# A change to a kernel

A Trainium2 kernel in raw Bass. Each change is traced through the code before it is run; then its result is given, and at the end why.

## The reference

~~~python
import numpy as np
import jax
import jax.numpy as jnp
def _softmax(x, axis=-1):
    return jax.nn.softmax(x, axis=axis)
def _gelu(x):
    return jax.nn.gelu(x, approximate=True)
def _silu(x):
    return jax.nn.silu(x)
def _sigmoid(x):
    return jax.nn.sigmoid(x)
def _layernorm(x, axis=-1, eps=1e-05):
    m = jnp.mean(x, axis=axis, keepdims=True)
    v = jnp.var(x, axis=axis, keepdims=True)
    return (x - m) / jnp.sqrt(v + eps)
def _scatter_add(tgt, idx, src, axis=0):
    return tgt.at[idx].add(src)
def _segment_sum(src, seg, n):
    return jax.ops.segment_sum(src, seg, n)
kernel_name = 'mk_xattn_ffn_d1_seqx_r4_490dae'
def setup_inputs(seed: int=0):
    np.random.seed(seed)
    _w = jnp.asarray
    def _rec_inputs():
        import jax
        import jax.numpy as jnp
        _rk = jax.random.key(seed)
        x = 7.22e-05 + 1 * jax.random.normal(jax.random.fold_in(_rk, 1), (2, 1024, 256), jnp.float32)
        _lenS = 1024 - jax.random.randint(jax.random.fold_in(_rk, 7), (2,), 0, max(1, 1024 // 4) + 1, jnp.int32)
        _lenS2 = 77 - jax.random.randint(jax.random.fold_in(_rk, 8), (2,), 0, max(1, 77 // 4) + 1, jnp.int32)
        _ctx_1024P = jax.random.normal(jax.random.fold_in(_rk, 11), (2, 16, 256), jnp.float32)
        _ctx_1024c = jax.random.dirichlet(jax.random.fold_in(_rk, 511), 0.3 * jnp.ones((16,), jnp.float32), (2, 77))
        _ctx_1024t = jnp.einsum('bsk,bkd->bsd', _ctx_1024c, _ctx_1024P)
        _ctx_1024t = _ctx_1024t * jax.lax.rsqrt(jnp.mean(jnp.square(_ctx_1024t)) + 1e-12) * 0.953939
        ctx_1024 = 0.000227908 + 0.99994 * (_ctx_1024t + 0.3 * jax.random.normal(jax.random.fold_in(_rk, 611), (2, 77, 256), jnp.float32))
        return (x, ctx_1024)
    x, ctx_1024 = _rec_inputs()
    def _L0_xattn_setup():
        import jax, jax.numpy as jnp
        import numpy as np
        EMBED_DIM = 256
        N_HEAD = 16
        HEAD_DIM = EMBED_DIM // N_HEAD
        key = jax.random.key(seed)
        k1, k2, k3, k4, k5, k6 = jax.random.split(key, 6)
        B, T, MEM = (4, 512, 64)
        x = jax.random.normal(k1, (B, T, EMBED_DIM), dtype=jnp.float32)
        ext_mem = jax.random.normal(k2, (B, MEM, EMBED_DIM), dtype=jnp.float32)
        W_attn = jax.random.normal(k3, (EMBED_DIM, 3 * EMBED_DIM), dtype=jnp.float32) / np.sqrt(EMBED_DIM)
        b_attn = jax.random.normal(k4, (3 * EMBED_DIM,), dtype=jnp.float32) * 0.02
        W_proj = jax.random.normal(k5, (EMBED_DIM, EMBED_DIM), dtype=jnp.float32) / np.sqrt(EMBED_DIM)
        b_proj = jax.random.normal(k6, (EMBED_DIM,), dtype=jnp.float32) * 0.02
        return {'x': x, 'ext_mem': ext_mem, 'W_attn': W_attn, 'b_attn': b_attn, 'W_proj': W_proj, 'b_proj': b_proj}
    _L0_xattn_all = _L0_xattn_setup()
    _L0_xattn_in = {k: v for k, v in _L0_xattn_all.items() if k in ('W_attn', 'b_attn', 'W_proj', 'b_proj')}
    del _L0_xattn_all
    def _L0_ffn_setup():
        import jax, jax.numpy as jnp
        import numpy as np
        EPS = 1e-06
        LN_EPS = 1e-05
        def _absmean_core(W):
            gamma = jnp.mean(jnp.abs(W)) + EPS
            Ws = W / gamma
            Wq = jnp.sign(Ws) * jnp.minimum(jnp.round(jnp.abs(Ws)), 1.0)
            return (Wq, gamma)
        @jax.custom_vjp
        def absmean(W):
            return _absmean_core(W)[0]
        def _absmean_fwd(W):
            Wq, gamma = _absmean_core(W)
            return (Wq, gamma)
        def _absmean_bwd(gamma, g):
            return (g / gamma,)
        absmean.defvjp(_absmean_fwd, _absmean_bwd)
        def layernorm(x, w, b, eps=LN_EPS):
            mu = jnp.mean(x, axis=-1, keepdims=True)
            var = jnp.mean((x - mu) ** 2, axis=-1, keepdims=True)
            return (x - mu) * jax.lax.rsqrt(var + eps) * w + b
        key = jax.random.key(seed)
        k1, k2, k3 = jax.random.split(key, 3)
        d, h = (256, 1024)
        B, T = (8, 512)
        return {'x': jax.random.normal(k1, (B, T, d), jnp.float32), 'W_fc': jax.random.normal(k2, (h, d), jnp.float32), 'ln_w': jnp.ones((h,), jnp.float32), 'ln_b': jnp.zeros((h,), jnp.float32), 'W_proj': jax.random.normal(k3, (d, h), jnp.float32)}
    _L0_ffn_all = _L0_ffn_setup()
    _L0_ffn_in = {k: v for k, v in _L0_ffn_all.items() if k in ('W_fc', 'ln_w', 'ln_b', 'W_proj')}
    del _L0_ffn_all
    return {'x': x, 'ctx_1024': ctx_1024, 'L0_xattn_W_attn': _L0_xattn_in['W_attn'], 'L0_xattn_b_attn': _L0_xattn_in['b_attn'], 'L0_xattn_W_proj': _L0_xattn_in['W_proj'], 'L0_xattn_b_proj': _L0_xattn_in['b_proj'], 'L0_ffn_W_fc': _L0_ffn_in['W_fc'], 'L0_ffn_ln_w': _L0_ffn_in['ln_w'], 'L0_ffn_ln_b': _L0_ffn_in['ln_b'], 'L0_ffn_W_proj': _L0_ffn_in['W_proj']}
def reference(x, ctx_1024, L0_xattn_W_attn, L0_xattn_b_attn, L0_xattn_W_proj, L0_xattn_b_proj, L0_ffn_W_fc, L0_ffn_ln_w, L0_ffn_ln_b, L0_ffn_W_proj):
    import jax
    import jax.numpy as jnp
    def _L0_xattn_ref(x, ext_mem, W_attn, b_attn, W_proj, b_proj):
        import jax, jax.numpy as jnp
        import numpy as np
        EMBED_DIM = 256
        N_HEAD = 16
        HEAD_DIM = EMBED_DIM // N_HEAD
        B, T, C = x.shape
        qkv = x @ W_attn + b_attn
        q, k, v = jnp.split(qkv, 3, axis=2)
        to_heads = lambda t: t.reshape(B, -1, N_HEAD, HEAD_DIM).transpose(0, 2, 1, 3)
        q, k, v = (to_heads(q), to_heads(k), to_heads(v))
        mem_k = to_heads(ext_mem)
        k = jnp.concatenate([mem_k, k], axis=2)
        v = jnp.concatenate([mem_k, v], axis=2)
        mem_len = k.shape[2] - T
        att = jnp.einsum('bhtd,bhsd->bhts', q, k) * (1.0 / np.sqrt(HEAD_DIM))
        causal = jnp.tril(jnp.ones((T, T), dtype=bool))
        full_mask = jnp.concatenate([jnp.ones((T, mem_len), dtype=bool), causal], axis=1)
        att = jnp.where(full_mask[None, None], att, -jnp.inf)
        att = jax.nn.softmax(att, axis=-1)
        y = jnp.einsum('bhts,bhsd->bhtd', att, v)
        y = y.transpose(0, 2, 1, 3).reshape(B, T, C)
        return y @ W_proj + b_proj
    def _L0_ffn_ref(x, W_fc, ln_w, ln_b, W_proj):
        import jax, jax.numpy as jnp
        import numpy as np
        EPS = 1e-06
        LN_EPS = 1e-05
        def _absmean_core(W):
            gamma = jnp.mean(jnp.abs(W)) + EPS
            Ws = W / gamma
            Wq = jnp.sign(Ws) * jnp.minimum(jnp.round(jnp.abs(Ws)), 1.0)
            return (Wq, gamma)
        @jax.custom_vjp
        def absmean(W):
            return _absmean_core(W)[0]
        def _absmean_fwd(W):
            Wq, gamma = _absmean_core(W)
            return (Wq, gamma)
        def _absmean_bwd(gamma, g):
            return (g / gamma,)
        absmean.defvjp(_absmean_fwd, _absmean_bwd)
        def layernorm(x, w, b, eps=LN_EPS):
            mu = jnp.mean(x, axis=-1, keepdims=True)
            var = jnp.mean((x - mu) ** 2, axis=-1, keepdims=True)
            return (x - mu) * jax.lax.rsqrt(var + eps) * w + b
        h = jnp.einsum('btd,hd->bth', x, absmean(W_fc))
        h = jax.nn.gelu(h, approximate=False)
        h = layernorm(h, ln_w, ln_b)
        return jnp.einsum('bth,dh->btd', h, absmean(W_proj))
    x = x + _L0_xattn_ref(_layernorm(x, axis=-1), ctx_1024, L0_xattn_W_attn, L0_xattn_b_attn, L0_xattn_W_proj, L0_xattn_b_proj)
    x = x + _L0_ffn_ref(_layernorm(x, axis=-1), L0_ffn_W_fc, L0_ffn_ln_w, L0_ffn_ln_b, L0_ffn_W_proj)
    return x
_drawn_inputs = setup_inputs
def setup_inputs(seed=0):
    import zlib
    import numpy as np
    out = dict(_drawn_inputs(seed))
    spreads = {'L0_ffn_ln_w': (1.0, 0.2), 'L0_ffn_ln_b': (0.0, 0.1)}
    factors = {'L0_xattn_b_attn': 3.191}
    for name, (base, spread) in spreads.items():
        noise = np.random.default_rng([zlib.crc32(name.encode()), seed]).standard_normal(out[name].shape)
        drawn = base * np.exp(spread * noise) if base else spread * noise
        out[name] = jnp.asarray(drawn.astype(out[name].dtype))
    for name, factor in factors.items():
        out[name] = (out[name] * factor).astype(out[name].dtype)
    return out
~~~

## The kernel

This version passes the check below. Parts that the changes do not touch are left out, as marked.

~~~python
from contextlib import ExitStack
import concourse.bass as bass
from concourse import mybir
F32 = mybir.dt.float32
BF16 = mybir.dt.bfloat16
F16 = mybir.dt.float16
ALU = mybir.AluOpType
ACT = mybir.ActivationFunctionType
AX = mybir.AxisListType
B, T, D = 2, 1024, 256
MEM = 77
NH, HD = 16, 16
H = 1024
P = 128
KD = D // P
HG = 4
GB = NH // HG
# ... lines 18 to 22 left out
CH = 512
NC = B * T // CH
CB = T // CH
TT = CH // P
HJ = H // P
LN_EPS = 1e-5
# ... lines 29 to 32 left out
KR = len(PAIRS) * HD
KM = KR + 3
# ... lines 35 to 41 left out
NS = len(STEPS)
# ... lines 43 to 64 left out
PRIME, DMA_PRIME = 1, 16
PB = 4
LAG = 2
def build(nc, x, ctx_in, w_attn, b_attn, w_proj, b_proj, w_fc, ln_w, ln_b, w_out, out):
# ... lines 69 to 78 left out
    with ExitStack() as es:
        def sb(name, shape, dt=F32):
            return es.enter_context(nc.sbuf_tensor(name, shape, dt))
        def sem(name):
            return es.enter_context(nc.semaphore(name))
        def sems(name, n):
            return [sem(f"{name}{i}") for i in range(n)]
        ps = es.enter_context(nc.psum_tensor("ps", [P, 8, CH], F32))
        ident = sb("ident", [P, P])
        identh = sb("identh", [P, P], BF16)
        identt = sb("identt", [P, P], F16)
        ones = sb("ones", [P, P])
        mean_w = sb("mean_w", [P, P])
        nhalf = sb("nhalf", [P, TT])
        wqkv = sb("wqkv", [P, KD, 3 * D])
        wpr = sb("wpr", [P, KD, D])
# ... lines 95 to 100 left out
        w2 = sb("w2", [P, HJ, D + 2])
        c1 = sb("c1", [P, D])
# ... lines 103 to 124 left out
        lnb_wide = stq_m[1][:, :, :].rearrange("p h s -> p (h s)")[:, 0:2 * HJ * P].bitcast(F32)
        lnb_wide = lnb_wide.rearrange("p (j m) -> p j m", m=P)
        x_a = [sb(f"x_a{i}", [P, TT, D]) for i in range(2)]
        xn = sb("xn", [P, TT, D])
        xnT = sb("xnT", [P, KD, CH])
        stats = sb("stats", [P, TT, 6])
        mv = sb("mv", [P, TT, 2])
# ... lines 132 to 134 left out
        resid = [sb(f"resid{i}", [P, CH]) for i in range(2)]
        vtile = [sb(f"vtile{i}", [P, NH, 2 * HD]) for i in range(2)]
        vctx = sb("vctx", [MEM, B, NH, 2 * HD])
# ... lines 138 to 144 stand in the diff
            words = a * b // (1 if dt == F32 else 2)
            v = v[:, first:first + words]
            return (v if dt == F32 else v.bitcast(dt)).rearrange("p (a b) -> p a b", b=b)
        yraw = room(stq_m[0], 0, (GB, CH))
        yn = room(stq_m[1], 0, (TT, D))
        ynT = room(stq_m[1], TT * D, (KD, CH))
        xb = room(stk_m[0], 0, (TT, D))
        x2 = room(stk_m[0], TT * D, (TT, D))
        x2c = room(stk_m[1], 0, (TT, D))
        o_t = room(stk_m[1], TT * D, (TT, D))
        hi = room(stq_e[1], 0, (KD, CH), F16)
        lo = room(stq_e[1], KD * CH // 2, (KD, CH), F16)
        g_lo = stk_e[0][:, :, :].rearrange("p h s -> p (h s)")[:, 0:HJ * CH].bitcast(F32)
        g_hi = stq_e[0][:, :, :].rearrange("p h s -> p (h s)")[:, 0:HJ * CH].bitcast(F32)
        gel = [(g_lo if j < HJ // 2 else g_hi)[:, (j % (HJ // 2)) * CH:(j % (HJ // 2) + 1) * CH] for j in range(HJ)]
        sq = probs
        tern_a = probs[0][:, :, :].rearrange("p h t -> p (h t)").bitcast(F16)[:, 0:HJ * D]
        tern_b = probs[1][:, :, :].rearrange("p h t -> p (h t)").bitcast(F16)
        tern_fcv = tern_b[:, 0:HJ * D].rearrange("p (j d) -> p j d", d=D)
# ... lines 164 to 174 stand in the diff
        w2_ready, cc_full, cc_read = sem("w2_ready"), sem("cc_full"), sem("cc_read")
        ctx_full, ctx_p1, ctx_p2, ctx_p3 = sem("ctx_full"), sem("ctx_p1"), sem("ctx_p2"), sem("ctx_p3")
        ctx_st, vctx_ready = sem("ctx_st"), sem("vctx_ready")
        x_ld = sems("x_ld", 2)
        ve_ready, rs_ready, xn_ready = sem("ve_ready"), sem("rs_ready"), sems("xn_ready", 2)
        xT_full, xT_evac = sem("xT_full"), sem("xT_evac")
        qk_full = sems("qk_full", 2)
        p1_ready, p2_ready, p3_ready = sems("p1_ready", 2), sems("p2_ready", 2), sems("p3_ready", 2)
        r_ready = sems("r_ready", 2)
        qk_st, v_full, v_ready, v_st = sems("qk_st", 2), sems("v_full", 2), sems("v_ready", 2), sems("v_st", 2)
        m_ld = sems("m_ld", 2)
        e_ld = sems("e_ld", 2)
        vs_ld = sems("vs_ld", 2)
        mx_full, mx_read = sems("mx_full", 2), sems("mx_read", 2)
        mp_ready, mt_full, mr_ready = sem("mp_ready"), sem("mt_full"), sem("mr_ready")
        mr_st, mr_ld = sem("mr_st"), sem("mr_ld")
        sc_full, pr_ready, sel_ready = sems("sc_full", 2), sems("pr_ready", 2), sems("sel_ready", 2)
# ... lines 192 to 204 stand in the diff
        CT = ps[:, 6, 0:B * KD * MEM]
        WT = ps[:, 7, :].bitcast(F16)
        SC = [ps[:, 0:2, :], ps[:, 2:4, :]]
# ... lines 208 to 217 stand in the diff
        def prime(eng, value, *signals):
            for signal in signals:
                eng.sem_inc(signal, value)
        def wait_apart(eng, signal, count):
            if not isinstance(count, int):
                count = eng.to_reg(count)
            eng.wait_ge(const_ready, 6)
            eng.wait_ge(signal, count)
        def wait_all(eng, *waits):
            waits = [(sig, count if isinstance(count, int) else eng.to_reg(count)) for sig, count in waits]
            for signal, count in waits:
                eng.wait_ge(signal, count)
        def occ(i, off):
# ... lines 231 to 237 stand in the diff
            sp.dma_start(lnb[:, :], ln_b.rearrange("(p j) -> p j", j=HJ)).then_inc(small_ld, 16)
            for b in range(B):
                sp.dma_start(ctx_t[:, b, :], ctx_in[b]).then_inc(ctx_ld, 16)
# ... lines 241 to 244 left out
            sp.dma_start(wpr[:, :, :], w_proj.rearrange("(k p) n -> p k n", p=P)).then_inc(late_ld, 16)
# ... lines 246 to 253 left out
            with sp.Fori(0, B) as i:
# ... lines 255 to 257 left out
                for hf in range(CB):
                    n = 2 * i + hf
                    for m in range(2 * KD):
                        pb = m % 2
                        sp.wait_ge(p3_ready[pb], PRIME + 2 * n + m // 2 + 1)
                        dst = (q_st if m < KD else k_st)[2 * i + m % KD]
# ... lines 264 to 302 left out
            def slot(i, u, more_m, more_e):
# ... lines 304 to 313 left out
                sp.wait_ge(y_ready[0], PRIME + g + 1)
# ... lines 315 to 317 left out
                sp.wait_ge(y_ready[1], PRIME + g + 1)
                sp.dma_start(y_scr[g // GB, g % GB, :, CH:T], ystage[1][:, :]).then_inc(y_st[1], 16)
            with sp.Fori(0, NG // 2 - 1) as i:
                slot(i, 0, True, True)
                slot(i, 1, True, True)
            slot(NG // 2 - 1, 0, False, True)
            slot(NG // 2 - 1, 1, False, False)
# ... lines 325 to 342 stand in the diff
            pool.wait_ge(pool_own, 4)
            for t in (ident, identh, identt):
                pool.affine_select(out=t[:, :], in_=t[:, :], compare_op=ALU.not_equal, fill=1.0, base=0,
                                   pattern=[[-1, P]], channel_multiplier=1).then_inc(const_ready, 1)
            pool.affine_select(out=window[:, S - P:S], in_=window[:, S - P:S], compare_op=ALU.is_ge, fill=BIG,
                               base=0, pattern=[[-1, P]], channel_multiplier=1).then_inc(const_ready, 1)
            pool.memset(ones[:, :], 1.0).then_inc(const_ready, 1)
            pool.memset(nhalf[:, :], -0.5).then_inc(pool_own, 1)
            pool.memset(mean_w[:, :], 1.0 / (H * D)).then_inc(const_ready, 1)
            for par in range(2):
                pool.memset(vtile[par][:, :, HD:2 * HD], 1.0).then_inc(ones_ready, 1)
# ... lines 354 to 360 stand in the diff
                               ctx_p[:, 1, :, :].rearrange("p m t -> p (m t)"), ALU.subtract).then_inc(ctx_p3, 1)
            with pool.Fori(0, B) as i:
                for hf in range(CB):
                    n = 2 * i + hf
                    pool.wait_ge(ve_ready, n + 1)
                    pool.tensor_tensor(rs[:, :], ve[:, :], nhalf[:, :], ALU.pow).then_inc(rs_ready, 1)
                    for m in range(2 * KD):
                        pb = m % 2
                        pool.wait_ge(p2_ready[pb], 2 * n + m // 2 + 1)
                        pool.tensor_tensor(parts[pb][:, 2, :], resid[pb][:, :], parts[pb][:, 1, :],
                                           ALU.subtract).then_inc(p3_ready[pb], 1)
            def slot(i, u):
                g = 2 * i + u
                for s, (c, j, col, tok, w) in enumerate(STEPS):
# ... lines 375 to 378 left out
                    for k in range(2):
                        wait_apart(pool, pr_ready[k], PRIME + NS * g + s + 1)
                        part = probs[(NS * u + s) % PB][0:rows, 2 * k:2 * k + 2, a:a + dw]
                        pool.affine_select(out=part, in_=part, compare_op=ALU.is_ge, fill=0.0,
                                           base=tok + a + MEM - P * j, pattern=[[0, 2], [1, dw]],
                                           channel_multiplier=-1).then_inc(sel_ready[k], 1)
            with pool.Fori(0, NG // 2) as i:
                slot(i, 0)
# ... lines 387 to 412 stand in the diff
            act.activation(ctx_p[:, 0, :, :].rearrange("p m t -> p (m t)"), CT, ACT.Copy).then_inc(ctx_p1, 1)
            for r in range(2 * KD):
                act.wait_ge(wt_full, r + 1)
                k = r % KD
                src = WT.rearrange("p (j c) -> p j c", c=P)
                dst = fcT[:, k, :, :] if r < KD else wT[:, :, k * P:(k + 1) * P]
# ... lines 419 to 425 stand in the diff
                    n = 2 * i + hf
                    for k in range(KD):
                        if k == 0:
                            act.wait_ge(xT_full, PRIME + n + 1)
                            act.wait_ge(v_full[1], PRIME + 2 * n)
                        act.activation(xnT[:, k, :], XT[:, k, :], ACT.Copy).then_inc(xT_evac, 1)
                    for m in range(2 * KD):
                        pb, use = m % 2, 2 * n + m // 2
                        act.wait_ge(qk_full[pb], use + 1)
                        act.wait_ge(qk_st[pb], DMA_PRIME + 16 * use)
                        act.activation(parts[pb][:, 0, :], QK[pb], ACT.Identity, bias=bqk[:, m:m + 1])\
                            .then_inc(p1_ready[pb], 1)
            def slot(i, u):
                g = 2 * i + u
                def save(c):
                    act.wait_ge(pv_done, PB + NS * g + CEND[c] + 1)
                    act.wait_ge(y_st[c], DMA_PRIME + 16 * g)
                    act.activation(ystage[c][:, :], ACC, ACT.Copy).then_inc(y_ready[c], 1)
                for s, (c, j, col, tok, w) in enumerate(STEPS):
                    rows = P if j < KB - 1 else LAST
                    for k in range(2):
                        act.wait_ge(sc_full[k], PRIME + NS * g + s + 1)
                        act.wait_ge(pv_done, NS * g + s + 1)
                        act.activation(probs[(NS * u + s) % PB][0:rows, 2 * k:2 * k + 2, 0:w], SC[k][0:rows, :, 0:w],
                                       ACT.Exp, scale=HD ** -0.5).then_inc(pr_ready[k], 1)
                    if s == CEND[0] + LAG:
                        save(0)
                save(1)
            with act.Fori(0, NG // 2) as i:
# ... lines 455 to 476 stand in the diff
                own[0] += 1
                ins.then_inc(signal, 1)
                dve.wait_ge(signal, own[0])
            for par in range(2):
                dve.memset(stk_e[par][KR:KM, :, :], 1.0).then_inc(ones_ready, 1)
            dve.wait_ge(ctx_ld, 16 * B)
            dve.tensor_copy(vctx[:, :, :, 0:HD], ctx_t[:, :, :].rearrange("p b (h d) -> p b h d", d=HD))\
# ... lines 484 to 486 left out
            chain(dve.tensor_tensor(ctx_r[:, :], CT, flat[0], ALU.subtract))
# ... lines 488 to 583 left out
            dve.wait_ge(ones_ready, 7)
            max_pass(0, None)
            with dve.Fori(0, NG // 2 - 1) as i:
                for u in range(2):
# ... lines 588 to 658 stand in the diff
                for k in range(KD):
                    m = b * KD + k
                    ins = pe.transpose(CT[:, m * MEM:(m + 1) * MEM], ctx_t[:, b, k * P:(k + 1) * P],
                                       ident[0:MEM, 0:MEM])
            ins.then_inc(ctx_full, 1)
            pe.wait_ge(abs_ready, 2)
            pe.matmul(VV[0][:, 0:2], mean_w[:, :], gam[:, 0:2], start=True, stop=True).then_inc(gam_full, 1)
            for r in range(2 * KD):
# ... lines 667 to 669 left out
                for j in range(HJ):
                    src = tern_fcv[:, j, k * P:(k + 1) * P] if r < KD else tern_outv[:, k, j:H:HJ]
                    ins = pe.transpose(WT[:, j * P:(j + 1) * P], src, identt[:, :])
# ... lines 673 to 675 left out
            for which in range(2):
                for j in range(HJ):
                    lhs, rhs = (ones[:, :], w2[:, j, 0:D]) if which == 0 else (lnb_wide[:, j, :], wT[:, j, :])
                    ins = pe.matmul(VV[which], lhs, rhs, start=(j == 0), stop=(j == HJ - 1))
# ... lines 680 to 718 left out
            def slot(i, u, more):
# ... lines 720 to 740 left out
                for s, (c, j, col, tok, w) in enumerate(STEPS):
# ... lines 742 to 744 left out
                    for k in range(2):
                        pe.wait_ge(pr_ready[k], PRIME + NS * g + s)
                        for h in (2 * k, 2 * k + 1):
                            ins = pe.matmul(SC[k][0:rows, h % 2, 0:w], stk_e[u][0:KM, h, j * P:j * P + rows],
# ... lines 749 to 761 left out
            for nu in range(NU):
                max_heads(0, 0, nu, range(HG))
                if nu == UA + 1:
                    turn_rows(0)
            pe.wait_ge(ones_ready, 7)
            with pe.Fori(0, NG // 2 - 1) as i:
                slot(i, 0, True)
                slot(i, 1, True)
            slot(NG // 2 - 1, 0, True)
# ... lines 771 to 804 stand in the diff
                    for k in range(KD):
                        for part in (hi, lo):
# ... lines 807 to 828 stand in the diff
    import numpy as _np
    import concourse.bacc as _bacc
# ... lines 831 to 842 left out
~~~

## The check

Each version is built for the chip and then run in the instruction-level simulator with its race detector on. The run must end, and the outputs must be finite and agree with the reference within bounds. A version can fail by a data race, a semaphore race, a deadlock, NaN or inf, wrong values, a read of memory that it has not written, or a refusal by the build. The simulator fills memory that was never written with NaN and refuses most reads of bytes that still belong to an earlier tile.

## Change 1, to the kernel above

~~~diff
--- before.py
+++ after.py
@@ -138,7 +138,7 @@
         ctx_t = sb("ctx_t", [MEM, B, D])
         ctx_p = sb("ctx_p", [P, 3, B * KD, MEM], BF16)
         ctx_r = sb("ctx_r", [P, B * KD * MEM])
-        rden = [sb(f"rden{i}", [P, NH]) for i in range(2)]
+        rden = [sb(f"rden{i}", [P, 2 * NH]) for i in range(2)]
         def room(t, first, shape, dt=F32):
             v = t[:, :, :].rearrange("p a b -> p (a b)").bitcast(F32)
             a, b = shape
@@ -164,11 +164,14 @@
         tern_outv = tern_b[:, HJ * D:2 * HJ * D].rearrange("p (k h) -> p k h", h=H)
         ssq2 = sb("ssq2", [P, CH])
         ssq = sb("ssq", [P, CH])
-        fst = sb("fst", [P, 8])
-        t1 = sb("t1", [P, D])
+        moments = [sb(f"moments{i}", [P, 2, 2]) for i in range(2)]
+        msq = [sb(f"msq{i}", [P, 2]) for i in range(2)]
+        ve_h = [sb(f"ve_h{i}", [P, 2]) for i in range(2)]
+        rs_h = [sb(f"rs_h{i}", [P, 2]) for i in range(2)]
+        t1 = sb("t1", [P, 2, D])
         fc_ld, wo_ld, small_ld, qkvw_ld = sem("fc_ld"), sem("wo_ld"), sem("small_ld"), sem("qkvw_ld")
         late_ld, ctx_ld = sem("late_ld"), sem("ctx_ld")
-        dve_w, dve_a, dve_b, dve_c, pool_own = sem("dve_w"), sem("dve_a"), sem("dve_b"), sem("dve_c"), sem("pool_own")
+        dve_w, dve_a, dve_b, pool_own = sem("dve_w"), sem("dve_a"), sem("dve_b"), sem("pool_own")
         const_ready, ones_ready = sem("const_ready"), sem("ones_ready")
         abs_ready, gam_full = sem("abs_ready"), sem("gam_full")
         tern_ready, wt_full, wt_read = sem("tern_ready"), sem("wt_full"), sem("wt_read")
@@ -192,13 +195,14 @@
         pv_done = sem("pv_done")
         y_ready, y_st = sems("y_ready", CB), sems("y_st", CB)
         c_ld, x3_ld, xb_ready = sem("c_ld"), sem("x3_ld"), sem("xb_ready")
-        yt_full, yn_ready = sem("yt_full"), sems("yn_ready", 2)
-        big_full, ynT_ready, hi_ready, lo_ready = sem("big_full"), sem("ynT_ready"), sem("hi_ready"), sem("lo_ready")
-        pj_full, x2_ready, x2c_ready = sem("pj_full"), sems("x2_ready", 2), sem("x2c_ready")
-        ve3, rs3, xn3 = sem("ve3"), sem("rs3"), sem("xn3")
-        fc_full, gel_ready, sq_ready, ssq_ready = sem("fc_full"), sem("gel_ready"), sem("sq_ready"), sem("ssq_ready")
-        fo_full, ve4, rs4 = sems("fo_full", 2), sem("ve4"), sem("rs4")
-        o_ready, o_st = sems("o_ready", 2), sem("o_st")
+        yt_full, yn_ready, dve_y = sem("yt_full"), sem("yn_ready"), sem("dve_y")
+        at_full, ynT_ready = sem("at_full"), sem("ynT_ready")
+        pj_full, x2_ready, dve_x, x2c_ready = sem("pj_full"), sem("x2_ready"), sem("dve_x"), sem("x2c_ready")
+        ve3, rs3, xn3, ln_full = sem("ve3"), sem("rs3"), sem("xn3"), sem("ln_full")
+        hi_ready, lo_ready = sem("hi_ready"), sem("lo_ready")
+        fc_full, gel_ready, sq_ready, ssq_ready = sem("fc_full"), sem("gel_ready"), sems("sq_ready", 2), sem("ssq_ready")
+        fo_full, fo_read, dve_e, ve4, rs4 = sem("fo_full"), sem("fo_read"), sem("dve_e"), sem("ve4"), sem("rs4")
+        o_ready, o_st = sem("o_ready"), sem("o_st")
         XT = ps[:, 0:2, :]
         QK = [ps[:, 2, :], ps[:, 3, :]]
         VV = [ps[:, 4, 0:D], ps[:, 5, 0:D]]
@@ -208,10 +212,10 @@
         MX = [ps[:, 4, :], ps[:, 5, :]]
         ACC = ps[:, 6, :]
         MT = ps[0:3 * HG * TT, 7, 0:P // 2].bitcast(BF16)
-        YT = [ps[:, 0, :], ps[:, 1, :]]
-        BIGT = ps[:, 2:4, :]
+        YT = [ps[:, 0:2, :], ps[:, 2:4, :]]
+        AT, LN = ps[:, 0:2, :], ps[:, 2:4, :]
         FC = [ps[:, 4, :], ps[:, 5, :]]
-        FO = [ps[:, 6, 0:D + 2], ps[:, 7, 0:D + 2]]
+        FO = ps[:, 6:8, :]
         block = es.enter_context(nc.Block())
         def two_halves(i):
             return [(hf, 2 * i + hf) for hf in range(2)]
@@ -231,7 +235,7 @@
             return i + off // 2
         @block.sync
         def _(sp):
-            prime(sp, PRIME, *xn_ready, *sc_full, yt_full, xb_ready)
+            prime(sp, PRIME, *xn_ready, *sc_full)
             sp.dma_start(raw_fc, w_fc.rearrange("(p j) d -> p j d", j=HJ)).then_inc(fc_ld, 16)
             sp.dma_start(raw_out, w_out.rearrange("(k p) h -> p k h", p=P)).then_inc(wo_ld, 16)
             sp.dma_start(lnw[:, :], ln_w.rearrange("(p j) -> p j", j=HJ)).then_inc(small_ld, 16)
@@ -325,18 +329,26 @@
             for c in range(CB):
                 sp.wait_ge(y_st[c], DMA_PRIME + 16 * NG)
             y_ch = y_scr.rearrange("b g p (c t) -> b c p g t", c=CB)
-            with sp.Fori(0, NC) as n:
-                sp.wait_ge(yt_full, PRIME + TT * n)
+            def load(n):
+                if not isinstance(n, int) or n > 0:
+                    sp.wait_ge(yt_full, 2 * n)
                 sp.dma_start(yraw[:, :, :], y_ch[n // CB, n % CB]).then_inc(c_ld, 16)
-                sp.wait_ge(xb_ready, PRIME + n)
+                if not isinstance(n, int) or n > 0:
+                    sp.wait_ge(xb_ready, n)
                 sp.dma_start(x_a[0][:, :, :], x_ch[n]).then_inc(x3_ld, 16)
-                for k in range(2):
-                    sp.wait_ge(o_ready[k], PRIME + 2 * n + 2)
+            def store(n):
+                sp.wait_ge(o_ready, TT * n + TT)
                 sp.dma_start(out_ch[n], o_t[:, :, :]).then_inc(o_st, 16)
+            load(0)
+            load(1)
+            with sp.Fori(2, NC) as n:
+                load(n)
+                store(n - 2)
+            store(NC - 2)
+            store(NC - 1)
             sp.wait_ge(o_st, DMA_PRIME + 16 * NC)
         @block.gpsimd
         def _(pool):
-            prime(pool, PRIME, *x2_ready, *o_ready)
             for t in (ident, identh, identt):
                 pool.memset(t[:, :], 0.0).then_inc(pool_own, 1)
             pool.memset(window[:, :], 0.0).then_inc(pool_own, 1)
@@ -354,7 +366,7 @@
             pool.memset(vctx[:, :, :, HD:2 * HD], 1.0).then_inc(vctx_ready, 1)
             for c in range(CB):
                 pool.memset(mpart[c][:, :, :, :], LOWEST).then_inc(ones_ready, 1)
-            pool.memset(w2[:, :, D:D + 2], 1.0).then_inc(ones_ready, 1)
+            pool.memset(w2[:, :, D:D + 2], 1.0 / H).then_inc(ones_ready, 1)
             pool.wait_ge(pool_own, 5)
             pool.wait_ge(ctx_p2, 1)
             pool.tensor_tensor(ctx_p[:, 2, :, :].rearrange("p m t -> p (m t)"), ctx_r[:, :],
@@ -387,26 +399,45 @@
                 slot(i, 1)
             pool.wait_ge(late_ld, 32)
             pool.wait_ge(cc_read, 2)
-            with pool.Fori(0, NC) as n:
+            def with_bias(n):
                 pool.wait_ge(x3_ld, 16 * n + 16)
-                pool.wait_ge(x2_ready[0], PRIME + 2 * n)
-                pool.wait_ge(x2_ready[1], PRIME + 2 * n)
+                if not isinstance(n, int):
+                    pool.wait_ge(x2_ready, 2 * n)
                 pool.tensor_tensor(xb[:, :, :], x_a[0][:, :, :],
                                    bpr[:, :].rearrange("p (o d) -> p o d", o=1).to_broadcast([P, TT, D]),
                                    ALU.add).then_inc(xb_ready, 1)
+            def deviations(n):
                 pool.wait_ge(ve3, n + 1)
                 pool.tensor_tensor(rs[:, :], ve[:, :], nhalf[:, :], ALU.pow).then_inc(rs3, 1)
-                pool.wait_ge(o_ready[0], PRIME + 2 * n)
-                pool.wait_ge(o_ready[1], PRIME + 2 * n)
+            def hidden_deviations(n, pair):
+                pool.wait_ge(ve4, 2 * n + pair + 1)
+                pool.tensor_tensor(rs_h[pair][:, :], ve_h[pair][:, :], nhalf[:, 0:2], ALU.pow).then_inc(rs4, 1)
+            def squares(n):
+                for j in range(HG):
+                    pool.wait_ge(gel_ready, HJ * n + j + 1)
+                    pool.tensor_tensor(sq[0][:, j, :], gel[j], gel[j], ALU.mult).then_inc(sq_ready[0], 1)
+            def with_c2(n):
+                if not isinstance(n, int):
+                    pool.wait_ge(o_ready, TT * n)
                 pool.tensor_tensor(x2c[:, :, :], x2[:, :, :],
                                    c2[:, :].rearrange("p (o d) -> p o d", o=1).to_broadcast([P, TT, D]),
                                    ALU.add).then_inc(x2c_ready, 1)
-                for tt in range(TT):
-                    pool.wait_ge(ve4, TT * n + tt + 1)
-                    pool.tensor_tensor(fst[:, 6:7], fst[:, 5:6], nhalf[:, 0:1], ALU.pow).then_inc(rs4, 1)
+            with_bias(0)
+            deviations(0)
+            squares(0)
+            with_c2(0)
+            with pool.Fori(1, NC) as n:
+                with_bias(n)
+                hidden_deviations(n - 1, 0)
+                deviations(n)
+                hidden_deviations(n - 1, 1)
+                squares(n)
+                with_c2(n)
+            hidden_deviations(NC - 1, 0)
+            hidden_deviations(NC - 1, 1)
         @block.scalar
         def _(act):
-            prime(act, PRIME, *v_full, ssq_ready)
+            prime(act, PRIME, *v_full)
             prime(act, PB, pv_done)
             prime(act, DMA_PRIME, *qk_st, *y_st)
             act.wait_ge(ctx_full, 1)
@@ -419,7 +450,7 @@
                 act.activation(dst, src, ACT.Copy).then_inc(wt_read, 1)
             for which, dst in enumerate((c1, c2)):
                 act.wait_ge(cc_full, which + 1)
-                act.activation(dst[:, :], VV[which], ACT.Copy).then_inc(cc_read, 1)
+                act.activation(dst[:, :], VV[which], ACT.Copy, scale=(-1.0, 1.0)[which]).then_inc(cc_read, 1)
             act.wait_ge(qkvw_ld, 48)
             with act.Fori(0, B) as i:
                 for hf in range(CB):
@@ -455,22 +486,21 @@
                 slot(i, 0)
                 slot(i, 1)
             with act.Fori(0, NC) as n:
-                act.wait_ge(big_full, 2 * n + 1)
+                act.wait_ge(at_full, n + 1)
                 for k in range(KD):
-                    act.activation(ynT[:, k, :], BIGT[:, k, :], ACT.Copy).then_inc(ynT_ready, 1)
-                act.wait_ge(big_full, 2 * n + 2)
+                    act.activation(ynT[:, k, :], AT[:, k, :], ACT.Copy).then_inc(ynT_ready, 1)
+                act.wait_ge(ln_full, n + 1)
                 for k in range(KD):
-                    act.activation(hi[:, k, :], BIGT[:, k, :], ACT.Copy).then_inc(hi_ready, 1)
+                    act.activation(hi[:, k, :], LN[:, k, :], ACT.Copy).then_inc(hi_ready, 1)
                 for j in range(HJ):
                     act.wait_ge(fc_full, HJ * n + j + 1)
                     act.activation(gel[j], FC[j % 2], ACT.Gelu).then_inc(gel_ready, 1)
-                act.wait_ge(ssq_ready, PRIME + n)
-                for j in range(HJ):
+                for j in range(HG, HJ):
                     act.wait_ge(gel_ready, HJ * n + j + 1)
-                    act.activation(sq[j // HG][:, j % HG, :], gel[j], ACT.Square).then_inc(sq_ready, 1)
+                    act.activation(sq[1][:, j % HG, :], gel[j], ACT.Square).then_inc(sq_ready[1], 1)
         @block.vector
         def _(dve):
-            prime(dve, PRIME, xT_full, *p3_ready, x2c_ready, xn3)
+            prime(dve, PRIME, xT_full, *p3_ready)
             prime(dve, DMA_PRIME, *v_st, o_st)
             own = [0]
             def chain(ins, signal=dve_w):
@@ -588,71 +618,87 @@
                     max_pass(2 * i + u + 1, CB * (2 * i + u) + 1)
             max_pass(NG - 1, CB * (NG - 2) + 1)
             rows_out(CB * (NG - 1) + 1)
-            with dve.Fori(0, NC) as n:
-                per_n = TT + 2 * TT + 1 + 5 * TT
-                base = per_n * n
-                cnt = [0]
-                def mark(ins):
-                    cnt[0] += 1
-                    ins.then_inc(dve_c, 1)
-                    return base + cnt[0]
+            def normalise(n):
+                for pair in range(2):
+                    tiles = slice(2 * pair, 2 * pair + 2)
+                    dve.wait_ge(yt_full, 2 * n + pair + 1)
+                    y4 = YT[pair].rearrange("p t (h r) -> p (t h) r", r=2 * HD)
+                    dve.reciprocal(rden[pair][:, :], y4[:, :, HD]).then_inc(dve_y, 1)
+                    dve.wait_ge(dve_y, 2 * n + pair + 1)
+                    dve.tensor_tensor(yn[:, tiles, :].rearrange("p t (h d) -> p (t h) d", d=HD), y4[:, :, 0:HD],
+                                      rden[pair][:, :].rearrange("p (h o) -> p h o", o=1).to_broadcast([P, 2 * NH, HD]),
+                                      ALU.mult).then_inc(yn_ready, 1)
+            def second_norm(n):
+                dve.wait_ge(xb_ready, n + 1)
+                if not isinstance(n, int):
+                    dve.wait_ge(x2c_ready, n)
+                for pair in range(2):
+                    tiles = slice(2 * pair, 2 * pair + 2)
+                    dve.wait_ge(pj_full, 2 * n + pair + 1)
+                    dve.tensor_tensor(x2[:, tiles, :], FC[pair].rearrange("p (t d) -> p t d", d=D), xb[:, tiles, :],
+                                      ALU.add).then_inc(x2_ready, 1)
+                    dve.wait_ge(x2_ready, 2 * n + pair + 1)
+                    for tt in range(2 * pair, 2 * pair + 2):
+                        dve.bn_stats(stats[:, tt, :], x2[:, tt, :]).then_inc(dve_x, 1)
+                wait_apart(dve, dve_x, 2 * TT * n + TT)
                 for tt in range(TT):
-                    yb = tt % 2
-                    dve.wait_ge(yt_full, PRIME + TT * n + tt + 1)
-                    y4 = YT[yb].rearrange("p (h r) -> p h r", r=2 * HD)
-                    dve.wait_ge(dve_c, mark(dve.reciprocal(rden[yb][:, :], y4[:, :, HD])))
-                    dve.tensor_tensor(yn[:, tt, :].rearrange("p (h d) -> p h d", d=HD), y4[:, :, 0:HD],
-                                      rden[yb][:, :].rearrange("p (h o) -> p h o", o=1).to_broadcast([P, NH, HD]),
-                                      ALU.mult).then_inc(yn_ready[yb], 1)
-                dve.wait_ge(xb_ready, PRIME + n + 1)
-                dve.wait_ge(x2c_ready, PRIME + n)
-                for tt in range(TT):
-                    yb = tt % 2
-                    dve.wait_ge(pj_full, TT * n + tt + 1)
-                    dve.tensor_tensor(x2[:, tt, :], FC[yb][:, 0:D], xb[:, tt, :], ALU.add).then_inc(x2_ready[yb], 1)
-                    dve.wait_ge(x2_ready[yb], PRIME + 2 * n + tt // 2 + 1)
-                    v = mark(dve.bn_stats(stats[:, tt, :], x2[:, tt, :]))
-                    wait_apart(dve, dve_c, v)
-                    last = mark(dve.bn_aggr(mv[:, tt, :], stats[:, tt, :]))
-                dve.wait_ge(dve_c, last)
-                dve.wait_ge(xn3, PRIME + TT * n)
+                    dve.bn_aggr(mv[:, tt, :], stats[:, tt, :]).then_inc(dve_x, 1)
+                dve.wait_ge(dve_x, 2 * TT * n + 2 * TT)
                 dve.tensor_scalar(ve[:, :], mv[:, :, 1], LN_EPS, None, ALU.add).then_inc(ve3, 1)
                 dve.wait_ge(rs3, n + 1)
                 for tt in range(TT):
                     dve.tensor_scalar(xn[:, tt, :], x2[:, tt, :], mv[:, tt, 0:1], rs[:, tt:tt + 1],
                                       ALU.subtract, ALU.mult).then_inc(xn3, 1)
+            def low_parts(n):
                 for k in range(KD):
                     dve.wait_ge(hi_ready, KD * n + k + 1)
-                    dve.tensor_tensor(lo[:, k, :], BIGT[:, k, :], hi[:, k, :], ALU.subtract).then_inc(lo_ready, 1)
-                dve.wait_ge(sq_ready, HJ * n + HJ // 2)
-                mark(dve.tensor_reduce(ssq[:, :], sq[0][:, :, :].rearrange("p j t -> p t j"), AX.X, ALU.add))
-                dve.wait_ge(sq_ready, HJ * n + HJ)
-                dve.tensor_reduce(ssq2[:, :], sq[1][:, :, :].rearrange("p j t -> p t j"), AX.X, ALU.add)\
-                    .then_inc(ssq_ready, 1)
-                dve.wait_ge(x2c_ready, PRIME + n + 1)
-                dve.wait_ge(o_st, DMA_PRIME + 16 * n)
-                for tt in range(TT):
-                    fb = tt % 2
-                    dve.wait_ge(fo_full[fb], 2 * n + tt // 2 + 1)
-                    v = mark(dve.tensor_scalar(fst[:, 0:2], FO[fb][:, D:D + 2], 1.0 / H, None, ALU.mult))
-                    dve.wait_ge(dve_c, v)
-                    v = mark(dve.tensor_tensor(fst[:, 2:3], fst[:, 0:1], fst[:, 0:1], ALU.mult))
-                    mark(dve.tensor_scalar(fst[:, 3:4], fst[:, 0:1], -1.0, None, ALU.mult))
-                    dve.wait_ge(dve_c, v)
-                    v = mark(dve.tensor_tensor(fst[:, 4:5], fst[:, 1:2], fst[:, 2:3], ALU.subtract))
-                    dve.wait_ge(dve_c, v)
-                    dve.tensor_scalar(fst[:, 5:6], fst[:, 4:5], LN_EPS, None, ALU.add).then_inc(ve4, 1)
-                    v = mark(dve.scalar_tensor_tensor(t1[:, :], c1[:, :], fst[:, 3:4], FO[fb][:, 0:D],
-                                                      ALU.mult, ALU.add))
-                    dve.wait_ge(dve_c, v)
-                    dve.wait_ge(rs4, TT * n + tt + 1)
-                    dve.scalar_tensor_tensor(o_t[:, tt, :], t1[:, :], fst[:, 6:7], x2c[:, tt, :],
-                                             ALU.mult, ALU.add).then_inc(o_ready[fb], 1)
-                    dve.wait_ge(o_ready[fb], PRIME + 2 * n + tt // 2 + 1)
-                assert cnt[0] == per_n, (cnt[0], per_n)
+                    dve.tensor_tensor(lo[:, k, :], LN[:, k, :], hi[:, k, :], ALU.subtract).then_inc(lo_ready, 1)
+            def sum_squares(n, half):
+                dve.wait_ge(sq_ready[half], HG * n + HG)
+                dve.tensor_reduce((ssq, ssq2)[half][:, :], sq[half][:, :, :].rearrange("p j t -> p t j"), AX.X,
+                                  ALU.add).then_inc(ssq_ready, 1)
+            def finish(n, pair):
+                if pair == 0:
+                    dve.wait_ge(x2c_ready, n + 1)
+                    dve.wait_ge(o_st, DMA_PRIME + 16 * n)
+                dve.wait_ge(fo_full, 2 * n + pair + 1)
+                own_base = 6 * n + 3 * pair
+                dve.tensor_copy(moments[pair][:, :, :], FO[:, :, D:D + 2]).then_inc(dve_e, 1)
+                dve.wait_ge(dve_e, own_base + 1)
+                dve.tensor_tensor(msq[pair][:, :], moments[pair][:, :, 0], moments[pair][:, :, 0], ALU.mult)                    .then_inc(dve_e, 1)
+                dve.scalar_tensor_tensor(t1[:, 0, :], c1[:, :], moments[pair][:, 0, 0:1], FO[:, 0, 0:D],
+                                         ALU.mult, ALU.add).then_inc(dve_e, 1)
+                dve.wait_ge(dve_e, own_base + 2)
+                dve.scalar_tensor_tensor(ve_h[pair][:, :], moments[pair][:, :, 1], LN_EPS, msq[pair][:, :],
+                                         ALU.add, ALU.subtract).then_inc(ve4, 1)
+                dve.scalar_tensor_tensor(t1[:, 1, :], c1[:, :], moments[pair][:, 1, 0:1], FO[:, 1, 0:D],
+                                         ALU.mult, ALU.add).then_inc(fo_read, 1)
+                dve.wait_ge(dve_e, own_base + 3)
+                dve.wait_ge(rs4, 2 * n + pair + 1)
+                dve.scalar_tensor_tensor(o_t[:, 2 * pair, :], t1[:, 0, :], rs_h[pair][:, 0:1], x2c[:, 2 * pair, :],
+                                         ALU.mult, ALU.add).then_inc(o_ready, 1)
+                dve.wait_ge(fo_read, PRIME + 2 * n + pair + 1)
+                dve.scalar_tensor_tensor(o_t[:, 2 * pair + 1, :], t1[:, 1, :], rs_h[pair][:, 1:2],
+                                         x2c[:, 2 * pair + 1, :], ALU.mult, ALU.add).then_inc(o_ready, 1)
+                dve.wait_ge(o_ready, TT * n + 2 * pair + 2)
+            normalise(0)
+            second_norm(0)
+            low_parts(0)
+            sum_squares(0, 0)
+            with dve.Fori(1, NC) as n:
+                normalise(n)
+                sum_squares(n - 1, 1)
+                finish(n - 1, 0)
+                second_norm(n)
+                low_parts(n)
+                finish(n - 1, 1)
+                sum_squares(n, 0)
+            sum_squares(NC - 1, 1)
+            finish(NC - 1, 0)
+            finish(NC - 1, 1)
         @block.tensor
         def _(pe):
-            prime(pe, PRIME, xT_evac, *r_ready, *v_ready, *pr_ready, *y_ready, *yn_ready, lo_ready)
+            prime(pe, PRIME, xT_evac, *r_ready, *v_ready, *pr_ready, *y_ready, fo_read)
             pe.wait_ge(const_ready, 6)
             pe.wait_ge(ctx_ld, 16 * B)
             for b in range(B):
@@ -771,34 +817,42 @@
             slot(NG // 2 - 1, 1, False)
             pe.wait_ge(late_ld, 32)
             pe.wait_ge(y_ready[1], PRIME + NG)
-            with pe.Fori(0, NC) as n:
+            def turn_attention(n):
                 pe.wait_ge(c_ld, 16 * n + 16)
+                if not isinstance(n, int):
+                    pe.wait_ge(lo_ready, KD * n)
                 for tt in range(TT):
-                    pe.wait_ge(yn_ready[tt % 2], PRIME + 2 * n + tt // 2)
                     for gg in range(GB):
-                        ins = pe.transpose(YT[tt % 2][:, gg * P:(gg + 1) * P], yraw[:, gg, tt * P:(tt + 1) * P],
-                                           ident[:, :])
-                    ins.then_inc(yt_full, 1)
-                pe.wait_ge(lo_ready, PRIME + KD * n)
+                        ins = pe.transpose(YT[tt // 2][:, tt % 2, gg * P:(gg + 1) * P],
+                                           yraw[:, gg, tt * P:(tt + 1) * P], ident[:, :])
+                    if tt % 2 == 1:
+                        ins.then_inc(yt_full, 1)
+            def turn_features(n):
                 for tt in range(TT):
-                    pe.wait_ge(yn_ready[tt % 2], PRIME + 2 * n + tt // 2 + 1)
+                    if tt % 2 == 0:
+                        pe.wait_ge(yn_ready, 2 * n + tt // 2 + 1)
                     for k in range(KD):
-                        ins = pe.transpose(BIGT[:, k, tt * P:(tt + 1) * P], yn[:, tt, k * P:(k + 1) * P], ident[:, :])
-                ins.then_inc(big_full, 1)
+                        ins = pe.transpose(AT[:, k, tt * P:(tt + 1) * P], yn[:, tt, k * P:(k + 1) * P], ident[:, :])
+                ins.then_inc(at_full, 1)
+            def project(n):
                 pe.wait_ge(ynT_ready, KD * n + KD)
+                if not isinstance(n, int):
+                    pe.wait_ge(gel_ready, HJ * n)
                 for tt in range(TT):
-                    pe.wait_ge(x2_ready[tt % 2], PRIME + 2 * n + tt // 2)
                     for k in range(KD):
-                        ins = pe.matmul(FC[tt % 2][:, 0:D], ynT[:, k, tt * P:(tt + 1) * P], wpr[:, k, :],
-                                        start=(k == 0), stop=(k == KD - 1))
-                    ins.then_inc(pj_full, 1)
+                        ins = pe.matmul(FC[tt // 2][:, (tt % 2) * D:(tt % 2 + 1) * D], ynT[:, k, tt * P:(tt + 1) * P],
+                                        wpr[:, k, :], start=(k == 0), stop=(k == KD - 1), skip_group_check=True)
+                    if tt % 2 == 1:
+                        ins.then_inc(pj_full, 1)
+            def turn_norm(n):
                 for tt in range(TT):
-                    pe.wait_ge(xn3, PRIME + TT * n + tt + 1)
+                    pe.wait_ge(xn3, TT * n + tt + 1)
                     for k in range(KD):
-                        ins = pe.transpose(BIGT[:, k, tt * P:(tt + 1) * P], xn[:, tt, k * P:(k + 1) * P], ident[:, :])
-                ins.then_inc(big_full, 1)
+                        ins = pe.transpose(LN[:, k, tt * P:(tt + 1) * P], xn[:, tt, k * P:(k + 1) * P], ident[:, :])
+                ins.then_inc(ln_full, 1)
+            def hidden(n):
                 pe.wait_ge(hi_ready, KD * n + KD)
-                pe.wait_ge(lo_ready, PRIME + KD * n + KD)
+                pe.wait_ge(lo_ready, KD * n + KD)
                 for j in range(HJ):
                     if j >= 2:
                         pe.wait_ge(gel_ready, HJ * n + j - 1)
@@ -807,22 +861,44 @@
                             ins = pe.matmul(FC[j % 2], fcT[:, k, j, :], part[:, k, :],
                                             start=(k == 0 and part is hi), stop=(k == KD - 1 and part is lo))
                     ins.then_inc(fc_full, 1)
-                pe.wait_ge(gel_ready, HJ * n + HJ)
-                for pair in range(TT // 2):
-                    for fb in range(2):
-                        tt = 2 * pair + fb
-                        pe.wait_ge(o_ready[fb], PRIME + 2 * n + pair)
-                        for j in range(HJ):
-                            pe.matmul(FO[fb][:, 0:D + 1], gel[j][:, tt * P:(tt + 1) * P], w2[:, j, 0:D + 1],
-                                      start=(j == 0), stop=(j == HJ - 1), skip_group_check=True)
-                    pe.wait_ge(ssq_ready, PRIME + n + 1)
-                    pe.wait_ge(dve_c, (8 * TT + 1) * n + 3 * TT + 1)
-                    for fb in range(2):
-                        tt = 2 * pair + fb
-                        pe.matmul(FO[fb][:, D + 1:D + 2], ssq[:, tt * P:(tt + 1) * P], ones[:, 0:1],
-                                  start=False, stop=False, skip_group_check=True)
-                        pe.matmul(FO[fb][:, D + 1:D + 2], ssq2[:, tt * P:(tt + 1) * P], ones[:, 0:1],
-                                  start=False, stop=True, skip_group_check=True).then_inc(fo_full[fb], 1)
+            def second(n, tt):
+                if tt == 0:
+                    pe.wait_ge(gel_ready, HJ * n + HJ)
+                if tt % 2 == 0:
+                    pe.wait_ge(fo_read, PRIME + 2 * n + tt // 2)
+                for j in range(HJ):
+                    pe.matmul(FO[:, tt % 2, 0:D + 1], gel[j][:, tt * P:(tt + 1) * P], w2[:, j, 0:D + 1],
+                              start=(j == 0), stop=(j == HJ - 1), skip_group_check=True)
+            def mean_squares(n, pair):
+                if pair == 0:
+                    pe.wait_ge(ssq_ready, 2 * n + 2)
+                for t in range(2):
+                    tt = 2 * pair + t
+                    for half, part in enumerate((ssq, ssq2)):
+                        ins = pe.matmul(FO[:, t, D + 1:D + 2], part[:, tt * P:(tt + 1) * P], w2[:, 0, D:D + 1],
+                                        start=False, stop=(half == 1), skip_group_check=True)
+                ins.then_inc(fo_full, 1)
+            turn_attention(0)
+            turn_features(0)
+            project(0)
+            turn_norm(0)
+            hidden(0)
+            with pe.Fori(1, NC) as n:
+                turn_attention(n)
+                second(n - 1, 0)
+                turn_features(n)
+                second(n - 1, 1)
+                mean_squares(n - 1, 0)
+                project(n)
+                second(n - 1, 2)
+                second(n - 1, 3)
+                mean_squares(n - 1, 1)
+                turn_norm(n)
+                hidden(n)
+            for pair in range(2):
+                second(NC - 1, 2 * pair)
+                second(NC - 1, 2 * pair + 1)
+                mean_squares(NC - 1, pair)
 _INS = ["x", "ctx_1024", "L0_xattn_W_attn", "L0_xattn_b_attn", "L0_xattn_W_proj", "L0_xattn_b_proj",
         "L0_ffn_W_fc", "L0_ffn_ln_w", "L0_ffn_ln_b", "L0_ffn_W_proj"]
 def kernel(**inputs):
~~~

### Trace

1. The hunks in order:
   - `rden` grows to `[P, 2*NH]`.
   - `fst` gives way to `moments`, `msq`, `ve_h`, `rs_h`; `t1` doubles.
   - `dve_c` goes and the semaphores are renamed.
   - `YT` becomes banks 0-1 and 2-3. `AT` is 0-1, `LN` 2-3, `FC` 4 and 5, `FO` 6-7.
   - Primes go for `yt_full`, `xb_ready`, `x2_ready`, `o_ready`, `ssq_ready`, `x2c_ready`, `xn3`, `yn_ready`, `lo_ready`; `fo_read` gains one.
   - SP splits into `load`/`store`.
   - Pool takes squares for j 0-3 and two-wide pows; the w2 columns become `1.0 / H`.
   - ACT negates c1 and squares j 4-7.
   - DVE and PE are software-pipelined by one chunk, with NC = 4.

2. Do the waits agree with the removed primes?
   - SP waits `yt_full, 2 * n` and PE adds two per chunk.
   - `xb_ready, n` and `n + 1` match one increment per chunk.
   - `x2_ready` counts two per chunk, `o_ready` four (`TT * n`), `xn3` four, `lo_ready` two.
   - `ssq_ready, 2 * n + 2` follows two reduces.
   - `fo_read` keeps PRIME in both PE's and DVE's waits. PE's prime precedes any DVE increment, since those follow `fo_full`.
   - `o_st` keeps DMA_PRIME. No stale PRIME remains on an unprimed signal.

3. Can SP stall? load(1) needs `yt_full` 2 and `xb_ready` 1, both from the n=0 prologue. Trip 2 issues load(2) at `yt_full` 4 and `xb_ready` 2, both reached in trip 1, then store(0) at `o_ready` 4, reached when DVE trip 1 finishes. DVE finish(1,0) waits `o_st` 16+16, which store(0) gives. Last: finish(3,0) wants store(2), issued after the loop at `o_ready` 12. No cycle here, and at most one transfer per DMA semaphore is outstanding: load(n) is issued only after the preceding data was consumed, and o_t is rewritten only after the preceding store landed.

4. Cycle among engines, trip 1?
   - PE: `turn_attention(1)`, `second(0,0)`, then `yn_ready` 3 and 4. DVE normalise(1) comes first and supplies them.
   - PE `mean_squares(0,0)` needs `ssq_ready` 2; DVE runs `sum_squares(0,1)` next.
   - DVE finish(0,0) needs `fo_full` 1 and `rs4` 1. Pool reaches `hidden_deviations(0,0)` after with_bias(1), which needs `x3_ld` 32 and `x2_ready` 2.
   - PE `second(0,2)` needs `fo_read` PRIME+1, given by finish(0,0).
   - second_norm(1) needs `x2c_ready` 1 (pool prologue) and `ve3`/`rs3` 2. Pool's `deviations(1)` precedes `hidden_deviations(0,1)`, matching DVE's second_norm before finish(0,1).
   - Pool with_c2(1) needs `o_ready` 4, from finish(0,1), which waits only on things already issued.
   - The epilogue issues `rs4` 7 and 8 for finish(3,0) and finish(3,1). The chain closes without a loop.

5. PSUM banks 0-3. PE writes AT over YT[0] after `yn_ready` 2n+1, by which the pair-0 multiply and its waited reciprocal are finished; DVE may then be reading YT[1], banks 2-3, which are different banks. LN is written after `xn3`, and `yn_ready` 2n+2 was waited earlier. turn_attention(n) rewrites 0-3 after project(n-1) waited ynT_ready and `lo_ready, KD * n`. In hi/lo, ACT reads bank 3 while DVE reads bank 2. No overlap.

6. Banks 4-5. project(n) waits `gel_ready, HJ * n`, so every Gelu read is done. Each bank holds two 256-column groups, both with start. The Trainium skill's PSUM page says a first matmul clears bits over the bank, not data. The even group has both k steps done before the odd group starts, so its sum stays. DVE reads bank 4 after `pj_full` 2n+1 while PE fills bank 5. hidden(n) follows `hi_ready`, downstream of both x2 reads.

7. Banks 6-7. `second(n,0)` and `second(n,1)` write separate banks. Column D+1 has its bit cleared by each bank's own start; ssq overwrites, ssq2 adds.

   Question: `fo_read` is attached to the `t1[:, 1, :]` instruction, while bank 6 is read by the earlier `t1[:, 0, :]`. Could PE overwrite bank 6 early? The skill's PSUM page calls VectorE's queue strict FIFO, and its VectorE page has the next op start once the pipe empties unless unheld. FIFO issue alone is not a completion proof. The passing code, though, already waits a `dve_c` count with a later increment of that semaphore in flight (`v` before the -1.0 op), a count that is meaningful only with completions in order. Between the two t1 instructions there is also a whole `ve_h` instruction. It holds under in-order completion; this is the weakest link.

8. SBUF reuse.
   - rs is rewritten after `ve3` n+1, with the old `xn3` wait removed. DVE passed `hi_ready` for n-1, which follows `ln_full`, which follows `xn3` for every tile, so rs, mv, x2 and xn are free of their old readers; `x2c_ready, n` covers x2's pool reader.
   - xb is rewritten after `x2_ready` 2n.
   - yn and rden are rewritten after DVE passed `pj_full`, downstream of turn_features(n-1).
   - gel[j]: ACT waits fc_full of chunk n, issued after second(n-1,3) and after `ssq_ready`, which covers pool's squares.
   - sq[0], sq[1], ssq and ssq2 are covered the same way: hidden(n) stands behind mean_squares(n-1,1).

9. finish counts. Three `dve_e` increments per call match `6 * n + 3 * pair`. moments is waited before its readers (+1), msq at +2, t1[0] at +3, t1[1] by fo_read. The closing `o_ready` wait frees t1 and rs_h for the next pair. rs_h is read only after `rs4`. dve_x gives eight per chunk: bn_stats to +4, bn_aggr to +8; both waits fit.

10. Values. Column D of w2 is 1/1024, so FO[D] is the mean, and ssq against `w2[:, 0, D:D + 1]` gives the mean square. `ve_h = (m2 + eps) - mean²`. c1 is negated in ACT, so `c1 * mean + FO` equals the old expression. Any other reader of c1 would lie in left-out lines. sq_ready is split 4/4, matching `HG * n + HG`.

11. Legality. Each DVE op has at most one PSUM tensor input; pool touches SBUF only. y4 merges (t h) contiguously, 2 x 16 x 32 over two whole banks. SBUF growth is about 1.2 KiB per partition against an unseen total. The semaphore count is unchanged: 27 removed, 27 added. Index `out_ch[n - 2]` stays in 0..1 for trips 2 and 3.

12. Forecast: a pass. The riskiest new access is PE rewriting bank 6 in `second(n - 1, 2)`, closed by `pe.wait_ge(fo_read, PRIME + 2 * n + tt // 2)` with in-order VectorE completion. Should that not hold, a data race would come first.

Verdict before the run: it passes the check (chance of passing: 83 in 100).

### Result

The version passed the check.

## Why change 1 passed

A near version produced NaN or inf:

~~~text
NonfiniteError: rden0 has 224 nonfinite elements, 0.341796875%
~~~

From that version to this one:

~~~diff
--- before.py
+++ after.py
@@ -236,5 +236,5 @@
         @block.sync
         def _(sp):
-            prime(sp, PRIME, *xn_ready, *sc_full, yt_full, xb_ready)
+            prime(sp, PRIME, *xn_ready, *sc_full)
             sp.dma_start(raw_fc, w_fc.rearrange("(p j) d -> p j d", j=HJ)).then_inc(fc_ld, 16)
             sp.dma_start(raw_out, w_out.rearrange("(k p) h -> p k h", p=P)).then_inc(wo_ld, 16)
~~~

The easiest place to break is the first wait of the new pipeline, in the prologue before its loop. DVE's `normalise(0)` does `dve.wait_ge(yt_full, 2 * n + pair + 1)`, which is 1 for pair 0 and 2 for pair 1. Only PE's `ins.then_inc(yt_full, 1)`, once per pair, may supply those counts. `prime(sp, PRIME, *xn_ready, *sc_full)` leaves `yt_full` and `xb_ready` at 0, so it does.

The near version differs in that line alone: it still primes both. With `yt_full` starting at 1, pair 0's wait is met before any transpose. `dve.reciprocal(rden[pair][:, :], y4[:, :, HD])` then reads whatever the attention phase has put in banks 0-1 so far. The message names the result, `rden0`, with 224 nonfinite elements. Zeros or other leftovers there are the likely source; the message does not say which. Pair 1's wait for 2 would likewise be met by pair 0's transposes, and `dve.wait_ge(xb_ready, n + 1)` would open one chunk early (neither shown by the message).

The old kernel kept the prime safe because its waits carried PRIME: `yt_full, PRIME + TT * n + tt + 1`. The rule comes from the code: where each increment adds 1, a wait for the k-th increment must ask for the semaphore's initial count plus k. A lower threshold is right only where slack is meant, as in ACT's `pv_done, NS * g + s + 1`, which leaves out PB because there are PB buffers.

The trace in hindsight. The forecast was right, and step 2 decided it: it matched unprimed signals to waits without PRIME, `yt_full` and `xb_ready` among them. The near version shows what one leftover prime does.

Step 11 is false: "27 removed, 27 added" and "The semaphore count is unchanged". Counting `dve_c` and the replaced group, 26 go and 27 come, a net gain of one; the build accepted it.

Step 7's doubt, whether `fo_read` on the `t1[:, 1, :]` instruction also covers the earlier read of bank 6, closed on in-order completion and partly on passing code. The checker accepts it; the run settles nothing about the chip. Steps 10 and 11 left other readers of `c1` and the space total to left-out lines, and the pass settles both for the checker.

To carry over. When a rewrite of a loop drops PRIME from the waits on a semaphore, check that the matching `prime` call drops that semaphore too, by working out the first trip's threshold against its initial value.
